# A change to a kernel

A Trainium2 kernel in raw Bass. Each change is traced through the code before it is run; then its result is given, and at the end why.

## The inputs

From the reference program:

~~~python
kernel_name = 'mk_conv_preact_d4_conv_nhwc192_0a1067'
~~~

The reference program's inputs, by name, type and shape:

~~~text
x: float32 [4, 32, 32, 192]
L0_conv_W_in: float32 [192, 768]
L0_conv_conv_w: float32 [384, 1, 3, 3]
L0_conv_conv_b: float32 [384]
L0_conv_W_x: float32 [384, 44]
L0_conv_W_dt: float32 [12, 384]
L0_conv_b_dt: float32 [384]
L0_conv_A_log: float32 [384, 16]
L0_conv_D_param: float32 [384]
L0_conv_W_out: float32 [384, 192]
L0_conv_gamma: float32 [384]
L0_conv_beta: float32 [384]
L1_conv_dw_kernel: float32 [7, 7, 1, 192]
L1_conv_dw_bias: float32 [192]
L1_conv_ln_gamma: float32 [192]
L1_conv_ln_beta: float32 [192]
L1_conv_w0: float32 [192, 768]
L1_conv_b0: float32 [768]
L1_conv_w1: float32 [768, 192]
L1_conv_b1: float32 [192]
L1_conv_gamma: float32 [192]
L2_conv_kernel: float32 [7, 12, 16, 16]
L3_conv_in_proj_w: float32 [899, 192]
L3_conv_conv_w: float32 [512, 1, 3, 3]
L3_conv_conv_b: float32 [512]
L3_conv_dt_bias: float32 [3]
L3_conv_A_log: float32 [12]
L3_conv_Ds: float32 [12]
L3_conv_norm_w: float32 [384]
L3_conv_out_proj_w: float32 [192, 384]
~~~

## The kernel

This version passes the check below. Parts that the changes do not touch are left out, as marked.

~~~python
from contextlib import ExitStack
import concourse.bass as bass
from concourse import mybir
F32 = mybir.dt.float32
BF16 = mybir.dt.bfloat16
U32 = mybir.dt.uint32
ALU = mybir.AluOpType
ACT = mybir.ActivationFunctionType
AX_X = mybir.AxisListType.X
NB, SIDE, C = 4, 32, 192
T = SIDE * SIDE
HALF = 512
CP = 96
CB = C // CP
DI, DB = 384, 3
NS = 16
RANK = 12
MLP, MB = 768, 6
K1 = 7
P3, P7 = SIDE + 2, SIDE + K1 - 1
HD, ND = 3, 4
SB = T // 128
BANK3 = (2, 4, 6, 2, 4)
GUARD = 27.631021115928547
TAPS2 = [(y, x) for y in range(3) for x in range(3) if (y, x) not in ((0, 0), (2, 2))]
TRI = [sum(T - 128 * i for i in range(s)) for s in range(SB + 1)]
ORDER = (0, 1, 3, 2)
TAPS_DVE, TAPS_PE, TAPS_POOL = range(23), range(23, 38), range(38, 49)
PRODUCTS = 8 + 2 * (len(TAPS_POOL) - 1) + 8
class Steps:
    def __init__(self, eng, sem, per_image, image):
        self.eng, self.sem, self.per, self.image, self.n = eng, sem, per_image, image, 0
    def done(self, ins):
        ins.then_inc(self.sem, 1)
        self.n += 1
        self.eng.wait_ge(self.sem, self.image * self.per + self.n)
    def end(self):
        assert self.n == self.per, (self.sem, self.n)
ACT_STEPS, DVE_STEPS, STAGES = 4, 133, 9
def build(nc, x, win, conv0, small0, alog0, wx, wdt, wout, dw1, small1, w0, b0, w1, ke,
          win3, conv3, small3, wz3, wout3, wdt3, ident, group, tri, onehot, out):
    with ExitStack() as ctx:
        def sb(name, shape, dt=F32):
            return ctx.enter_context(nc.sbuf_tensor(name, shape, dt))
        def sem(name):
            return ctx.enter_context(nc.semaphore(name))
        WIN = sb("WIN", [CP, CB, 2 * DI])
        CONV0 = sb("CONV0", [128, DB, 9])
        SMALL0 = sb("SMALL0", [128, 5, DB])
        D4 = sb("D4", [128, DB])
        A0 = sb("A0", [128, DB * NS])
        WX = sb("WX", [128, DB, RANK + 2 * NS])
        WDT = sb("WDT", [RANK, DI])
        WOUT = sb("WOUT", [128, DB, C])
        IDENT = sb("IDENT", [128, 128])
        GROUP = sb("GROUP", [CP, CP])
        TRIM = sb("TRIM", [128, 128])
        ONES = sb("ONES", [128, 128])
        ONEHOT = sb("ONEHOT", [3 * 2 * NS, 2 * NS, 128], BF16)
        GCOL = sb("GCOL", [128, 1])
        MHALF = sb("MHALF", [128, 1])
# ... lines 62 to 66 left out
        DSUM = sb("DSUM", [128, HD])
# ... lines 68 to 70 left out
        STREAM = sb("STREAM", [128, 4 * T])
        X = STREAM[0:CP, 0:2 * T].rearrange("p (c t) -> p c t", c=CB)
        XN = STREAM[0:CP, 2 * T:4 * T].rearrange("p (c t) -> p c t", c=CB)
        WEIGHT = STREAM[:, :].rearrange("p (k t) -> p k t", k=4)
        ST = sb("ST", [CP, CB, 2, 6])
        MV = sb("MV", [CP, CB, 2])
        GS = sb("GS", [CP, CB, 2])
        GM = sb("GM", [CP, CB, 2])
        GV = sb("GV", [CP, CB, 2])
        ARENA = sb("ARENA", [128, 43520])
        def area(at, n, p=128):
            return ARENA[0:p, at:at + n]
        DTU = area(0, 3 * T).rearrange("p (d t) -> p d t", d=DB)
        DTUX = area(0, 4 * T).rearrange("p (d t) -> p d t", d=DB + 1)
        U = area(3072, 3 * T).rearrange("p (d t) -> p d t", d=DB)
        DT = area(6144, 3 * T).rearrange("p (d t) -> p d t", d=DB)
        S = area(9216, 12 * T).rearrange("p (d k t) -> p d k t", d=DB, k=4)
        DEC = area(21504, 8 * T).rearrange("p (s o t) -> p s o t", s=4, o=2)
        RING = area(29696, 8 * T).rearrange("p (s t) -> p s t", s=8)
        NUM = area(37888, 2 * T).rearrange("p (s t) -> p s t", s=2)
        CM = area(39936, T)
        CS = area(40960, T)
        BCS = area(41984, T // 2, 96).bitcast(BF16)
        CM2 = area(42496, T)
        DIAG0 = area(12800, 9 * 128).rearrange("p (d k q) -> p d k q", d=1, k=9)
        PROD0 = area(15104, 2 * T).rearrange("p (s t) -> p s t", s=2)
        PADX = area(9216, DB * P3 * P3).rearrange("p (d h w) -> p d h w", d=DB, h=P3)
        SPA = [area(21504 + i * 3072, 3072) for i in range(5)]
        DTR = area(37888, T, RANK)
        BCF = area(38912, T, 2 * NS)
        BCH = area(39936, T // 2, 2 * NS).bitcast(BF16)
# ... lines 102 to 107 left out
        KE = area(36088, CB * 7 * C, CP).rearrange("p (c k n) -> p c k n", c=CB, k=7)
# ... lines 109 to 122 left out
        XC = area(0, 3 * T).rearrange("p (d t) -> p d t", d=DB)
        BCAT = area(3072, 2 * T).rearrange("p (c t) -> p c t", c=2)
        CCAT = area(5120, 2 * T).rearrange("p (c t) -> p c t", c=2)
        GT = area(7168, TRI[SB])
        DIFF = area(11776, TRI[SB])
        EE = area(16384, 2 * TRI[SB]).rearrange("p (s n) -> p s n", s=2)
        XT = area(25600, 2 * T).rearrange("p (s t) -> p s t", s=2)
        YACC = area(27648, 3 * T).rearrange("p (d t) -> p d t", d=DB)
        XJ = area(30720, ND * T).rearrange("p (k t) -> p k t", k=ND)
        DTS = area(34816, HD * SB)
        CUMS = area(34840, (HD + 1) * SB)
        CUM = area(34864, 3 * T).rearrange("p (d t) -> p d t", d=DB)
        CUMX = area(34864, 4 * T).rearrange("p (d t) -> p d t", d=DB + 1)
# ... lines 136 to 138 left out
        SPREAD = area(7168, 3 * T).rearrange("p (j t) -> p j t", j=HD)
        SPB = [area(22200 + 32 * i, HD * SB) for i in range(6)]
# ... lines 141 to 143 left out
        PS = ctx.enter_context(nc.psum_tensor("PS", [128, 8, HALF], F32))
        def banks(first, n=2, p=128):
            return PS[0:p, first:first + n, :].rearrange("p a n -> p (a n)")
        def inner(pad, k, size=P3):
            o = k // 2
            return pad[:, o:o + SIDE, o:o + SIDE]
        def grid(ap):
            return ap.rearrange("p (h w) -> p h w", h=SIDE)
        def turned(ap):
            return ap.rearrange("p (h w) -> p w h", h=SIDE)
        def sequence(ap, k):
            v = (grid, turned)[k % 2](ap)
            return v[:, ::-1, ::-1] if k >= 2 else v
        weights_in = sem("weights_in")
        x_in = sem("x_in")
        late_weights_in = sem("late_weights_in")
        out_written = sem("out_written")
        consts_ready = sem("consts_ready")
        a_exp_done = sem("a_exp_done")
        stage_done = sem("stage_done")
        settled = sem("settled")
        act_steps = sem("act_steps")
# ... lines 166 to 192 left out
        drive3_ready = sem("drive3_ready")
        h_ready = sem("h_ready")
        hsum_ready = sem("hsum_ready")
        c_row = sem("c_row")
        c_copied = sem("c_copied")
        ch_ready = sem("ch_ready")
        ch_added = sem("ch_added")
        y_out = sem("y_out")
        y_ready = sem("y_ready")
        mean_sum = [sem(f"mean_sum{i}") for i in range(2)]
        centered = [sem(f"centered{i}") for i in range(2)]
        squares = [sem(f"squares{i}") for i in range(3)]
        square_sum = [sem(f"square_sum{i}") for i in range(3)]
        z_ready = [sem(f"z_ready{i}") for i in range(2)]
# ... lines 207 to 221 left out
        products_merged = sem("products_merged")
# ... lines 223 to 235 left out
        xt_ready = sem("xt_ready")
        e_ready = sem("e_ready")
        m_ready = sem("m_ready")
        y3_ready = sem("y3_ready")
        yacc_added = sem("yacc_added")
        x_final = sem("x_final")
        WEIGHTS = [(WIN, win), (CONV0, conv0), (SMALL0, small0), (A0, alog0), (WX, wx), (WDT, wdt), (WOUT, wout),
                   (IDENT, ident), (GROUP, group), (TRIM, tri), (ONEHOT, onehot), (SMALL3, small3), (CONV3, conv3),
                   (SMALL1, small1), (DW1, dw1), (B0, b0)]
        LATE = [(W0, w0), (W1, w1), (KE, ke), (WIN3, win3), (WZ3, wz3), (WOUT3, wout3), (WDT3, wdt3)]
        def whole(ap):
            return ap[tuple(slice(None) for _ in ap.shape)]
        def settle(eng):
            eng.sem_inc(settled, 1)
        def stage_end(eng, b, n):
            settle(eng)
            eng.drain().then_inc(stage_done, 1)
            eng.wait_ge(stage_done, b * (5 * STAGES) + 5 * n)
            settle(eng)
        block = ctx.enter_context(nc.Block())
        @block.sync
        def _(sp):
            for to, of in WEIGHTS:
                sp.dma_start(whole(to), whole(of)).then_inc(weights_in, 16)
            with sp.Fori(0, NB) as b:
                sp.dma_start(X[:, :, :], x[bass.ds(b, 1)].rearrange("o p c t -> (o p) c t")).then_inc(x_in, 16)
                stage_end(sp, b, 1)
                stage_end(sp, b, 2)
                sp.dma_start(X[:, :, :], x[bass.ds(b, 1)].rearrange("o p c t -> (o p) c t")).then_inc(x_in, 16)
                for to, of in LATE:
                    sp.dma_start(to, whole(of)).then_inc(late_weights_in, 16)
                for n in range(3, STAGES):
                    stage_end(sp, b, n)
                sp.wait_ge(x_final, b + 1)
                sp.dma_start(out[bass.ds(b, 1)].rearrange("o p c t -> (o p) c t"), X[:, :, :]).then_inc(out_written, 16)
                sp.wait_ge(out_written, b * 16 + 16)
                settle(sp)
                stage_end(sp, b, STAGES)
        @block.gpsimd
        def _(pool):
            nc.gpsimd.memset(ONES[:, :], 1.0).then_inc(consts_ready, 1)
            nc.gpsimd.memset(GCOL[:, :], GUARD).then_inc(consts_ready, 1)
            nc.gpsimd.memset(MHALF[:, :], -0.5).then_inc(consts_ready, 1)
            nc.gpsimd.memset(EPS5[:, :], 1e-5).then_inc(consts_ready, 1)
            nc.gpsimd.memset(EPS6[:, :], 1e-6).then_inc(consts_ready, 1)
            def diagonals(to, w, blocks, taps, p):
                for d in range(blocks):
                    for i, t in enumerate(taps):
                        ins = nc.gpsimd.tensor_scalar(to[:, d, i, :], IDENT[0:p, 0:p], w(d, t), None, ALU.mult)
                return ins
            pool.wait_ge(weights_in, 16 * len(WEIGHTS))
            with pool.Fori(0, NB) as b:
                nc.gpsimd.memset(PADX[:, :, :, :], 0.0).then_inc(pads_clear, 1)
                diagonals(DIAG0, lambda d, t: CONV0[:, 1, t:t + 1], 1, range(9), 128).then_inc(diags_ready[0], 1)
                def add_products(to, slots, first, base, n, done):
                    pool.wait_ge(prod_first, b * 4 + first)
                    for i in range(base, base + n):
                        pool.wait_ge(prod_ready, b * PRODUCTS + (i + 1))
                        if i > base:
                            pool.wait_ge(prod_used, b * PRODUCTS + (i + 2))
                        nc.gpsimd.tensor_tensor(to, to, slots[:, i % 2, :], ALU.add).then_inc(prod_used, 1)
                    pool.wait_ge(prod_used, b * PRODUCTS + (base + n + 2))
                    pool.sem_inc(done, 1)
                add_products(U[:, 2, :], PROD0, 1, 0, 8, pool_conv_done[0])
                stage_end(pool, b, 1)
                with pool.Fori(0, DB) as d:
                    u0 = b * (DB * NS) + d * NS
                    for n in range(NS):
                        for k in range(3):
                            if k == 0:
                                pool.wait_ge(num_ready, u0 + b + (n + 1))
                            if k % 2 == 0:
                                pool.wait_ge(weight_ready, u0 * 2 + (2 * n + k // 2 + 1))
                            pool.wait_ge(ring_free, u0 * 4 + (4 * n + ORDER.index(k) + 1))
                            slot, weight, num = RING[:, (4 * n + k) % 8, :], WEIGHT[:, k, :], NUM[:, n % 2, :]
                            if k < 2:
                                ins = nc.gpsimd.tensor_tensor(slot, weight, num, ALU.mult)
                            else:
                                ins = nc.gpsimd.tensor_tensor(grid(slot), grid(weight), turned(num), ALU.mult)
                            ins.then_inc(drive_ready, 1)
                stage_end(pool, b, 2)
                diagonals(DIAG1, lambda d, t: DW1[:, d, t:t + 1], CB, TAPS_PE, CP).then_inc(diags_ready[1], 1)
                stage_end(pool, b, 3)
                nc.gpsimd.memset(PAD1[:, :, :, :], 0.0).then_inc(pads_clear, 1)
                for c in range(CB):
                    m = len(TAPS_POOL) - 1
                    add_products(YP1[:, c, :], PROD1, 2 + c, 8 + m * c, m, pool_conv_done[1])
                stage_end(pool, b, 4)
                nc.gpsimd.memset(PAD2[:, :, :, :], 0.0).then_inc(pads_clear, 1)
                diagonals(DIAG3, lambda d, t: CONV3[:, d + 3, t:t + 1], 2, range(9), 128).then_inc(diags_ready[2], 1)
                nc.gpsimd.memset(PAD3[:, :, :, :], 0.0).then_inc(pads_clear, 1)
                stage_end(pool, b, 5)
                add_products(XC[:, 2, :], PROD3, 4, PRODUCTS - 8, 8, pool_conv_done[2])
                stage_end(pool, b, 6)
                stage_end(pool, b, 7)
                with pool.Fori(0, HD) as j:
                    pool.wait_ge(xj_used, b * HD + j + 1)
                    settle(pool)
                    xc = XC[:, bass.ds(j, 1), :].rearrange("p o t -> p (o t)")
                    nc.gpsimd.tensor_copy(XJ[:, 0, :], xc).then_inc(xj_ready, 1)
                    pool.wait_ge(xj_ready, (b * HD + j) * ND + 1)
                    settle(pool)
                    for k in range(1, ND):
# ... lines 339 to 343 left out
        def _(act):
            act.wait_ge(weights_in, 16 * len(WEIGHTS))
            act.wait_ge(consts_ready, 5)
            nc.scalar.activation(A0[:, :], A0[:, :], ACT.Exp).then_inc(a_exp_done, 1)
            nc.scalar.activation(A3[:, :], SMALL3[:, 8:20], ACT.Exp).then_inc(a_exp_done, 1)
            with act.Fori(0, NB) as b:
                st = Steps(act, act_steps, ACT_STEPS, b)
                def softplus(values, biases, scratch, done):
                    t1, t2, t3, t4 = scratch[:4]
                    n = values[0].shape[-1]
                    for i, value in enumerate(values):
                        bias = {} if biases is None else {"bias": biases[:, i:i + 1]}
                        nc.scalar.activation(t3[:, i * n:(i + 1) * n], value, ACT.Relu, **bias)
                        last = nc.scalar.activation(t1[:, i * n:(i + 1) * n], value, ACT.Abs, **bias)
                    st.done(last)
                    st.done(nc.scalar.activation(t1, t1, ACT.Exp, scale=-1.0))
                    nc.scalar.activation(t2, t1, ACT.Ln, bias=1.0)
                    nc.scalar.activation(t4, t1, ACT.Identity, bias=MHALF[:, 0:1], scale=1.0 / 3.0).then_inc(done, 1)
                def group_std(layer):
                    act.wait_ge(gn_var, b * 4 + (layer + 1))
                    nc.scalar.activation(GV[:, :, 0], GV[:, :, 0], ACT.Sqrt, bias=EPS5[0:CP, 0:1]).then_inc(gn_std, 1)
                def layer_std(i, to, sums, n, eps):
                    act.wait_ge(square_sum[i], b + 1)
                    nc.scalar.activation(to, sums, ACT.Sqrt, bias=eps, scale=1.0 / n).then_inc(std_ready[i], 1)
                def products(to, slots, pad, w, taps, k, base):
                    for i, t in enumerate(taps):
                        view = pad[:, t // k:t // k + SIDE, t % k:t % k + SIDE]
                        if i == 0:
                            nc.scalar.activation(grid(to), view, ACT.Copy, scale=w[:, t:t + 1]).then_inc(prod_first, 1)
                            continue
                        n = base + i - 1
                        act.wait_ge(prod_used, b * PRODUCTS + (n + 1))
                        nc.scalar.activation(grid(slots[:, n % 2, :]), view, ACT.Copy, scale=w[:, t:t + 1]).then_inc(prod_ready, 1)
                group_std(0)
                for i in range(DB):
                    act.wait_ge(xval_ready, b * DB + (i + 1))
                    if i == 0:
                        act.wait_ge(pads_clear, b * 4 + 1)
                    nc.scalar.activation(inner(PADX[:, i], 3), grid(banks(2 * i)), ACT.Copy).then_inc(pad_filled, 1)
                act.wait_ge(pad_filled, b * DB + DB)
                products(U[:, 2, :], PROD0, PADX[:, 2], CONV0[:, 2, :], range(9), 3, 0)
                for i in range(DB):
                    act.wait_ge((conv_done, pe_conv_done[0], pool_conv_done[0])[i], b + 1)
                    src = banks(6) if i == 1 else U[:, i, :]
                    nc.scalar.activation(U[:, i, :], src, ACT.Silu, bias=SMALL0[:, 0, i:i + 1]).then_inc(u_ready, 1)
                act.wait_ge(dtr_ready, b + 1)
                nc.scalar.activation(DTR, banks(6, 2, RANK), ACT.Copy).then_inc(dtr_copied, 1)
                act.wait_ge(dtp_ready, b + 1)
                softplus([banks(2), banks(4), banks(6)], SMALL0[:, 1, :], SPA, softplus_logs)
                stage_end(act, b, 1)
                with act.Fori(0, DB) as d:
                    u0 = b * (DB * NS) + d * NS
                    dt = DT[:, bass.ds(d, 1), :].rearrange("p o t -> p (o t)")
                    for n in range(NS):
                        if n % 2 == 0:
                            for m in (n, n + 1):
                                a = A0[:, bass.ds(d * NS + m, 1)]
                                act.wait_ge(decay_free, u0 + (m + 1))
                                settle(act)
                                nc.scalar.activation(DEC[:, m % 4, 0, :], dt, ACT.Exp, scale=a)
                                nc.scalar.activation(DEC[:, m % 4, 1, :].rearrange("p (w h) -> p w h", w=SIDE),
                                                     turned(dt), ACT.Exp, scale=a).then_inc(decay_ready, 1)
                        for k in (0, 2):
                            s = S[:, bass.ds(d, 1), k:k + 2, :].rearrange("p o k t -> p (o k t)")
                            act.wait_ge(drive_ready, u0 * 3 + (3 * n + (2 if k == 0 else 3)))
                            if k == 2:
                                act.wait_ge(drive3_ready, u0 + (n + 1))
                            settle(act)
                            nc.scalar.activation(WEIGHT[:, k:k + 2, :].rearrange("p k t -> p (k t)"), s, ACT.Sigmoid,
                                                 bias=GCOL[:, 0:1], scale=A0[:, bass.ds(d * NS + n, 1)]).then_inc(weight_ready, 1)
                        if n >= 1:
                            act.wait_ge(c_row, u0 + n)
                            act.wait_ge(ch_ready, u0 + n)
                            nc.scalar.activation(CS, banks(6), ACT.Copy).then_inc(c_copied, 1)
                    act.wait_ge(c_row, u0 + NS)
                    act.wait_ge(ch_ready, u0 + NS)
                    nc.scalar.activation(CS, banks(6), ACT.Copy).then_inc(c_copied, 1)
                stage_end(act, b, 2)
                act.wait_ge(centered[0], b + 1)
                nc.scalar.activation(SQ0, Y0.rearrange("p d t -> p (d t)"), ACT.Square).then_inc(squares[0], 1)
                for i in range(DB):
                    act.wait_ge(z_ready[0], b * DB + (i + 1))
                    nc.scalar.activation(Z0[:, i, :], banks((4, 6, 0)[i]), ACT.Silu).then_inc(z_act[0], 1)
# ... lines 427 to 445 left out
                for i in range(5):
                    act.wait_ge(xbc_ready, b * 5 + (i + 1))
                    nc.scalar.activation(inner(PAD3[:, i], 3), grid(banks(BANK3[i])), ACT.Copy).then_inc(pad3_filled, 1)
                act.wait_ge(pad3_filled, b * 5 + 5)
                products(XC[:, 2, :], PROD3, PAD3[:, 2], CONV3[:, 2, :], range(9), 3, PRODUCTS - 8)
# ... lines 451 to 461 left out
                for s in range(SB):
                    act.wait_ge(g_ready, b * SB + (s + 1))
                    nc.scalar.activation(GT[:, TRI[s]:TRI[s + 1]], banks(2 * (s % 4))[:, 128 * s:T], ACT.Copy).then_inc(g_kept, 1)
                stage_end(act, b, 7)
                with act.Fori(0, HD) as j:
# ... lines 467 to 484 left out
        def _(dve):
            dve.wait_ge(a_exp_done, 2)
            dve.wait_ge(weights_in, 16 * len(WEIGHTS))
            nc.vector.tensor_scalar(A0[:, :], A0[:, :], -1.0, None, ALU.mult).then_inc(consts_ready, 1)
            nc.vector.tensor_scalar(A3[:, :], A3[:, :], -1.0, None, ALU.mult).then_inc(consts_ready, 1)
            nc.vector.tensor_scalar(D4[:, :], SMALL0[:, 2, :], 4.0, None, ALU.mult).then_inc(consts_ready, 1)
            nc.vector.tensor_reduce(DSUM[:, :], SMALL3[:, 20:32].rearrange("p (k j) -> p j k", k=ND), AX_X,
                                    ALU.add).then_inc(consts_ready, 1)
            dve.wait_ge(consts_ready, 9)
            with dve.Fori(0, NB) as b:
                st = Steps(dve, dve_steps, DVE_STEPS, b)
                v = nc.vector
                def group_norm(layer, to):
# ... lines 498 to 506 left out
                    v.tensor_copy(GS[:, :, 0], MV[:, :, 0])
                    v.tensor_tensor(GS[:, :, 1], GS[:, :, 1], MV[:, :, 1], ALU.add).then_inc(gn_stats, 1)
                    dve.wait_ge(gn_sums, b * 4 + (layer + 1))
                    st.done(v.tensor_copy(GM[:, :, :].rearrange("p c s -> p (c s)"), banks(0, 1, CP)[:, 0:2 * CB]))
# ... lines 511 to 532 left out
                def softplus(scratch, to):
                    e, log, top, t, mask = scratch[:5]
                    v.tensor_scalar(mask, e, 2.0 ** -8, None, ALU.is_lt)
                    st.done(v.tensor_tensor(t, t, e, ALU.mult))
                    st.done(v.scalar_tensor_tensor(t, t, 1.0, e, ALU.add, ALU.mult))
                    settle(dve)
                    st.done(v.copy_predicated(log, mask.bitcast(U32), t))
                    st.done(v.tensor_tensor(to, log, top, ALU.add))
                def reciprocal_std(i, to):
                    dve.wait_ge(std_ready[i], b + 1)
                    st.done(v.reciprocal(to, to))
# ... lines 544 to 571 left out
                def numerator(n, dtu, wait):
                    dve.wait_ge(b_row, wait)
                    v.tensor_tensor(NUM[:, n % 2, :], dtu.rearrange("p o t -> p (o t)"), banks(4), ALU.mult).then_inc(num_ready, 1)
                numerator(0, DTUX[:, 0:1, :], b * (DB * NS + 2) + 1)
                with dve.Fori(0, DB) as d:
                    u0 = b * (DB * NS) + d * NS
                    def weigh(n):
                        dve.wait_ge(hsum_ready, u0 + (n + 1))
                        dve.wait_ge(c_copied, u0 + (n + 1))
                        if n % 2 == 0:
                            dve.wait_ge(ch_added, (b * DB + d) * (NS // 2) + (n // 2 + 1))
                        v.tensor_tensor((CM, CM2)[n % 2], banks(0), CS, ALU.mult).then_inc(ch_ready, 1)
                    def merge(n):
                        dve.wait_ge(ch_ready, u0 + (n + 2))
                        v.tensor_tensor(CM, CM, CM2, ALU.add).then_inc(products_merged, 1)
                    for n in range(NS):
                        nxt = DTUX[:, bass.ds(d, 1), :] if n < NS - 1 else DTUX[:, bass.ds(d + 1, 1), :]
                        numerator(n + 1, nxt, u0 + 2 * b + (n + 2))
                        for k in ORDER:
                            if k == 0:
                                dve.wait_ge(decay_ready, u0 + (n + 1))
                            if k == 3:
                                dve.wait_ge(drive3_ready, u0 + (n + 2))
                            else:
                                dve.wait_ge(drive_ready, u0 * 3 + (3 * n + k + 4))
                            a, w = DEC[:, n % 4, k // 2, :], RING[:, (4 * n + k) % 8, :]
                            if k % 2:
# ... lines 599 to 601 left out
                            if k == 0:
                                if n >= 1:
                                    weigh(n - 1)
                                dve.wait_ge(weight_ready, u0 * 2 + (2 * n + 2))
                                dve.wait_ge(num_ready, u0 + b + (n + 1))
                                dve.wait_ge(ring_free, u0 * 4 + (4 * n + ORDER.index(3) + 1))
                                v.tensor_tensor(grid(RING[:, (4 * n + 3) % 8, :]), grid(WEIGHT[:, 3, :]),
                                                turned(NUM[:, n % 2, :]), ALU.mult).then_inc(drive3_ready, 1)
                            if k == 1 and n >= 2 and n % 2 == 0:
                                merge(n - 1)
                        dve.wait_ge(h_ready, u0 * 4 + (4 * n + 4))
                        dve.sem_inc(decay_free, 1)
                    weigh(NS - 1)
                    merge(NS - 1)
                    dve.wait_ge(y_out, b * DB + d + 1)
                    yd = Y0[:, bass.ds(d, 1), :].rearrange("p o t -> p (o t)")
                    ud = U[:, bass.ds(d, 1), :].rearrange("p o t -> p (o t)")
                    v.scalar_tensor_tensor(yd, ud, D4[:, bass.ds(d, 1)], banks(2), ALU.mult, ALU.add).then_inc(y_ready, 1)
                stage_end(dve, b, 2)
                dve.wait_ge(x_in, b * 32 + 32)
                for c in range(CB):
                    ins = v.tensor_scalar(XN[:, c, :], X[:, c, :], GM[:, c, 0:1], GV[:, c, 0:1], ALU.subtract, ALU.mult)
                ins.then_inc(xn_again, 1)
                dve.wait_ge(mean_sum[0], b + 1)
# ... lines 626 to 636 left out
                def residual(layer, first=2):
                    dve.wait_ge(layer_out[layer], b + 1)
                    for c in range(CB):
                        ins = v.tensor_tensor(X[:, c, :], X[:, c, :], banks(first + 2 * c, 2, CP), ALU.add)
                        if c == CB - 1 and layer < 3:
                            st.done(ins)
                    return ins
# ... lines 644 to 681 left out
                v.tensor_tensor(SPB[5].rearrange("p (j s) -> p s j", j=HD), banks(0, 1)[:, 0:HD * SB].rearrange("p (s j) -> p s j", j=HD),
                                SMALL3[:, 5:8].unsqueeze(1).to_broadcast([128, SB, HD]), ALU.add).then_inc(dtv_ready, 1)
                dve.wait_ge(softplus_logs3, b + 1)
                softplus(SPB, DTS)
# ... lines 686 to 694 left out
                for j in range(HD):
                    dve.wait_ge(row_ready, b * HD + (j + 1))
                    v.tensor_tensor_scan(CUM[:, j, :], banks(0), SPREAD[:, j, :], 0.0, ALU.add, ALU.max).then_inc(cum_ready, 1)
                    dve.wait_ge(cum_ready, b * HD + (j + 1))
                    diag = SPREAD[:, j, :].rearrange(by_block, s=SB)
# ... lines 700 to 707 left out
                def differences(j):
                    for s in range(SB):
                        cum = CUMX[:, bass.ds(j, 1), 128 * s:T].rearrange("p o t -> p (o t)")
                        ins = v.tensor_scalar(DIFF[:, TRI[s]:TRI[s + 1]], cum, CUMS[:, bass.ds(j * SB + s, 1)], 0.0,
                                              ALU.subtract, ALU.max)
                    ins.then_inc(diff_ready, 1)
# ... lines 714 to 758 left out
        def _(pe):
            pe.wait_ge(weights_in, 16 * len(WEIGHTS))
            pe.wait_ge(consts_ready, 9)
            pe.drain().then_inc(decay_free, 4)
            pe.drain().then_inc(ring_free, 8)
            pe.drain().then_inc(drive_ready, 3)
            pe.drain().then_inc(drive3_ready, 1)
            pe.drain().then_inc(ch_ready, 1)
            pe.drain().then_inc(ch_added, 1)
            pe.drain().then_inc(xj_used, 1)
            pe.drain().then_inc(y3_ready, 2)
            pe.drain().then_inc(xt_ready, 2)
            pe.drain().then_inc(prod_used, 2)
            pe.drain().then_inc(y_ready, 1)
            pe.drain().then_inc(yacc_added, 2)
            with pe.Fori(0, NB) as b:
                def mm(to, w, x, start=True, stop=True):
                    return nc.tensor.matmul(to, w, x, start=start, stop=stop)
                def project(first, p, w, x, kb):
                    for h in range(2):
                        for i in range(kb):
                            ins = mm(PS[0:p, first + h, :], w(i), x(i, h), i == 0, i == kb - 1)
                    return ins
                def cols(ap, h):
                    return ap[:, h * HALF:(h + 1) * HALF]
                def group_sums(layer):
                    pe.wait_ge(gn_stats, b * 4 + (layer + 1))
                    mm(PS[0:CP, 0, 0:2 * CB], GROUP[:, :], GS[:, :, :].rearrange("p c s -> p (c s)")).then_inc(gn_sums, 1)
                def sums(first, p, of, kb):
                    return project(first, p, lambda i: ONES[0:p, 0:p], lambda i, h: cols(of(i), h), kb)
                def diagonal_conv(first, p, diag, pad, taps, k):
                    for h in range(2):
                        for i, t in enumerate(taps):
                            view = pad[:, 16 * h + t // k:16 * h + t // k + 16, t % k:t % k + SIDE]
                            ins = mm(PS[0:p, first + h, :], diag[:, i, :], view, i == 0, i == len(taps) - 1)
                    return ins
                group_sums(0)
                pe.wait_ge(xn_ready[0], b + 1)
                for d in range(DB):
                    project(2 * d, 128, lambda i: WIN[:, i, 128 * d:128 * d + 128],
                            lambda i, h: cols(XN[:, i, :], h), CB).then_inc(xval_ready, 1)
                pe.wait_ge(diags_ready[0], b + 1)
                pe.wait_ge(pad_filled, b * DB + 2)
                diagonal_conv(6, 128, DIAG0[:, 0], PADX[:, 1], range(9), 3).then_inc(pe_conv_done[0], 1)
                pe.wait_ge(u_ready, b * DB + DB)
                project(6, RANK, lambda i: WX[:, i, 0:RANK], lambda i, h: cols(U[:, i, :], h), DB).then_inc(dtr_ready, 1)
                project(0, 2 * NS, lambda i: WX[:, i, RANK:RANK + 2 * NS], lambda i, h: cols(U[:, i, :], h), DB).then_inc(bc_ready, 1)
                pe.wait_ge(dtr_copied, b + 1)
                for d in range(DB):
                    ins = project(2 + 2 * d, 128, lambda i: WDT[:, 128 * d:128 * d + 128], lambda i, h: cols(DTR, h), 1)
                ins.then_inc(dtp_ready, 1)
                pe.wait_ge(bc_split, b + 1)
                stage_end(pe, b, 1)
                def row(first, r):
                    return project(first, 128, lambda i: ONEHOT[:, r, :], lambda i, h: cols(BCS, h), 1)
                row(4, 0).then_inc(b_row, 1)
                pe.wait_ge(num_ready, b * (DB * NS + 1) + 1)
                row(4, 1).then_inc(b_row, 1)
                with pe.Fori(0, DB) as d:
                    u0 = b * (DB * NS) + d * NS
                    def add_products(n):
                        pe.wait_ge(products_merged, (b * DB + d) * (NS // 2) + (n // 2 + 1))
                        if n == 1:
                            pe.wait_ge(y_ready, b * DB + d + 1)
                        for h in range(2):
                            ins = mm(PS[:, 2 + h, :], IDENT[:, :], cols(CM, h), n == 1, n == NS - 1)
                        ins.then_inc(ch_added, 1)
                    for n in range(NS):
                        if n >= 1:
                            pe.wait_ge(c_copied, u0 + n)
                        row(6, NS + n).then_inc(c_row, 1)
                        pe.wait_ge(ch_ready, u0 + (n + 1))
                        for i, k in enumerate(ORDER):
                            pe.wait_ge(h_ready, u0 * 4 + (4 * n + i + 1))
                            state = RING[:, (4 * n + k) % 8, :]
                            for h in range(2):
                                if k < 2:
                                    src = cols(state, h)
                                else:
                                    src = state.rearrange("p (w h) -> p h w", w=SIDE)[:, 16 * h:16 * h + 16, :]
                                ins = mm(PS[:, h, :], IDENT[:, :], src, i == 0, i == 3)
                            ins.then_inc(ring_free, 1)
                            if i == 0:
                                pe.wait_ge(num_ready, u0 + b + (n + 2))
                                row(4, (n + 2) % NS).then_inc(b_row, 1)
                            if i == 1 and n >= 2 and n % 2 == 0:
                                add_products(n - 1)
                        pe.wait_ge(ring_free, u0 * 4 + (4 * n + 12))
                        pe.sem_inc(hsum_ready, 1)
                    add_products(NS - 1)
                    pe.wait_ge(ch_added, (b * DB + d) * (NS // 2) + (NS // 2 + 1))
                    pe.sem_inc(y_out, 1)
                stage_end(pe, b, 2)
                sums(0, 128, lambda i: Y0[:, i, :], DB).then_inc(mean_sum[0], 1)
                pe.wait_ge(xn_again, b + 1)
                for d in range(DB):
                    if d == 2:
                        pe.wait_ge(centered[0], b + 1)
                    project((4, 6, 0)[d], 128, lambda i: WIN[:, i, DI + 128 * d:DI + 128 * d + 128],
                            lambda i, h: cols(XN[:, i, :], h), CB).then_inc(z_ready[0], 1)
                pe.wait_ge(squares[0], b + 1)
                sums(2, 128, lambda i: SQ0[:, i * T:(i + 1) * T], DB).then_inc(square_sum[0], 1)
                def project_out(first, w, of, kb):
                    for c in range(CB):
                        ins = project(first + 2 * c, CP, lambda i: w[:, i, CP * c:CP * c + CP], lambda i, h: cols(of(i), h), kb)
                    return ins
                pe.wait_ge(gated[0], b + 1)
                project_out(2, WOUT, lambda i: Y0[:, i, :], DB).then_inc(layer_out[0], 1)
                stage_end(pe, b, 3)
                pe.wait_ge(late_weights_in, b * (16 * len(LATE)) + 16 * len(LATE))
                group_sums(1)
                pe.wait_ge(xn_ready[1], b + 1)
                pe.wait_ge(diags_ready[1], b + 1)
                for c in range(CB):
# ... lines 873 to 879 left out
                for m in range(MB):
                    if m >= 2:
                        pe.wait_ge(gelu_done, b * MB + (m - 1))
                    project(4 + 2 * (m % 2), 128, lambda i: W0[:, i, 128 * m:128 * m + 128],
                            lambda i, h: cols(Y1[:, i, :], h), CB).then_inc(hidden_ready, 1)
                pe.wait_ge(gelu_done, b * MB + MB)
                project_out(0, W1, lambda i: G1[:, i, :], MB).then_inc(layer_out[1], 1)
# ... lines 887 to 900 left out
                def in3(first, blk):
                    return project(first, 128, lambda i: WIN3[:, i, 128 * blk:128 * blk + 128],
                                   lambda i, h: cols(XN[:, i, :], h), CB)
# ... lines 904 to 911 left out
                def spread_row(j):
                    pe.wait_ge(spread_ready, b * HD + (j + 1))
                    if j >= 1:
                        pe.wait_ge(cum_ready, b * HD + j)
                    sums(0, 128, lambda i: SPREAD[:, j, :], 1).then_inc(row_ready, 1)
# ... lines 917 to 937 left out
                    def outputs(k):
                        h0 = b * 12 + j * 4
                        pe.wait_ge(m_ready, h0 + (k + 1))
                        pe.wait_ge(xt_ready, h0 + (k + 3))
                        pe.wait_ge(yacc_added, h0 + (k + 1))
                        for h in range(2):
                            for s in range(4 * h + 4):
                                lo = max(HALF * h, 128 * s)
                                at = TRI[s] + lo - 128 * s
                                ins = mm(PS[:, 2 * (k % 2) + h, lo - HALF * h:HALF], XT[:, k % 2, 128 * s:128 * s + 128],
                                         EE[:, k % 2, at:at + HALF * (h + 1) - lo], s == 0, s == 4 * h + 3)
                        ins.then_inc(y3_ready, 1)
# ... lines 950 to 963 left out
                for d in range(DB):
                    project((4, 6, 0)[d], 128, lambda i: WZ3[:, i, 128 * d:128 * d + 128],
                            lambda i, h: cols(XN[:, i, :], h), CB).then_inc(z_ready[1], 1)
                pe.wait_ge(squares[2], b + 1)
                sums(2, 128, lambda i: SQ3[:, i * T:(i + 1) * T], DB).then_inc(square_sum[2], 1)
# ... lines 969 to 971 left out
def kernel(**inputs):
# ... lines 973 to 978 left out
    def cols(v, p):
        return np.ascontiguousarray(v.reshape(-1, p).T)
    def rows(w, p):
        return w.reshape(-1, p, w.shape[1]).transpose(1, 0, 2)
    def on_all(v):
        return np.broadcast_to(v.reshape(1, -1), (128, v.size))
# ... lines 985 to 1004 left out
    mult = (k6[:, None] + sign[:, None] * k6[None, :]) % 6 + 6 * (s6[:, None] ^ s6[None, :])
    py, px = np.ones((grp, 7), int), np.ones((grp, 7), int)
# ... lines 1007 to 1017 left out
    def doubled(v):
        return np.concatenate([v[:DI], v[DI:DI + 64], v[DI:DI + 64], v[DI + 64:], v[DI + 64:]], 0)
# ... lines 1020 to 1026 left out
    pick = np.tile(np.eye(2 * NS, dtype=np.float32), (3, 1))
# ... lines 1028 to 1030 left out
    for name in ("x", "win", "conv0", "small0", "alog0", "wx", "wdt", "wout", "dw1", "small1", "w0", "b0", "w1", "ke",
# ... lines 1032 to 1034 left out
        args.append(nc.dram_tensor(f"in_{name}", v.shape, mb.dt.from_np(v.dtype), kind="ExternalInput").ap())
    args.append(nc.dram_tensor("out_x", (NB, CP, CB, T), F32, kind="ExternalOutput").ap())
# ... lines 1037 to 1041 left out
~~~

## The check

Each version is built for the chip and then run in the instruction-level simulator with its race detector on. The run must end, and the outputs must be finite and agree with the reference within bounds. A version can fail by a data race, a semaphore race, a deadlock, NaN or inf, wrong values, a read of memory that it has not written, or a refusal by the build. The simulator fills memory that was never written with NaN and refuses most reads of bytes that still belong to an earlier tile.

## Change 1, to the kernel above

~~~diff
--- before.py
+++ after.py
@@ -49,9 +49,6 @@
         SMALL0 = sb("SMALL0", [128, 5, DB])
         D4 = sb("D4", [128, DB])
         A0 = sb("A0", [128, DB * NS])
-        WX = sb("WX", [128, DB, RANK + 2 * NS])
-        WDT = sb("WDT", [RANK, DI])
-        WOUT = sb("WOUT", [128, DB, C])
         IDENT = sb("IDENT", [128, 128])
         GROUP = sb("GROUP", [CP, CP])
         TRIM = sb("TRIM", [128, 128])
@@ -77,7 +74,7 @@
         GS = sb("GS", [CP, CB, 2])
         GM = sb("GM", [CP, CB, 2])
         GV = sb("GV", [CP, CB, 2])
-        ARENA = sb("ARENA", [128, 43520])
+        ARENA = sb("ARENA", [128, 44544])
         def area(at, n, p=128):
             return ARENA[0:p, at:at + n]
         DTU = area(0, 3 * T).rearrange("p (d t) -> p d t", d=DB)
@@ -92,6 +89,10 @@
         CS = area(40960, T)
         BCS = area(41984, T // 2, 96).bitcast(BF16)
         CM2 = area(42496, T)
+        YD = area(43520, T)
+        WDT = area(43520, DI, RANK)
+        WX = area(43904, DB * (RANK + 2 * NS)).rearrange("p (d n) -> p d n", d=DB)
+        WOUT = area(42512, DB * C).rearrange("p (d n) -> p d n", d=DB)
         DIAG0 = area(12800, 9 * 128).rearrange("p (d k q) -> p d k q", d=1, k=9)
         PROD0 = area(15104, 2 * T).rearrange("p (s t) -> p s t", s=2)
         PADX = area(9216, DB * P3 * P3).rearrange("p (d h w) -> p d h w", d=DB, h=P3)
@@ -156,6 +157,8 @@
             return v[:, ::-1, ::-1] if k >= 2 else v
         weights_in = sem("weights_in")
         x_in = sem("x_in")
+        step_weights_in = sem("step_weights_in")
+        wout_in = sem("wout_in")
         late_weights_in = sem("late_weights_in")
         out_written = sem("out_written")
         consts_ready = sem("consts_ready")
@@ -196,8 +199,7 @@
         c_row = sem("c_row")
         c_copied = sem("c_copied")
         ch_ready = sem("ch_ready")
-        ch_added = sem("ch_added")
-        y_out = sem("y_out")
+        yd_added = sem("yd_added")
         y_ready = sem("y_ready")
         mean_sum = [sem(f"mean_sum{i}") for i in range(2)]
         centered = [sem(f"centered{i}") for i in range(2)]
@@ -239,7 +241,7 @@
         y3_ready = sem("y3_ready")
         yacc_added = sem("yacc_added")
         x_final = sem("x_final")
-        WEIGHTS = [(WIN, win), (CONV0, conv0), (SMALL0, small0), (A0, alog0), (WX, wx), (WDT, wdt), (WOUT, wout),
+        WEIGHTS = [(WIN, win), (CONV0, conv0), (SMALL0, small0), (A0, alog0),
                    (IDENT, ident), (GROUP, group), (TRIM, tri), (ONEHOT, onehot), (SMALL3, small3), (CONV3, conv3),
                    (SMALL1, small1), (DW1, dw1), (B0, b0)]
         LATE = [(W0, w0), (W1, w1), (KE, ke), (WIN3, win3), (WZ3, wz3), (WOUT3, wout3), (WDT3, wdt3)]
@@ -259,9 +261,12 @@
                 sp.dma_start(whole(to), whole(of)).then_inc(weights_in, 16)
             with sp.Fori(0, NB) as b:
                 sp.dma_start(X[:, :, :], x[bass.ds(b, 1)].rearrange("o p c t -> (o p) c t")).then_inc(x_in, 16)
+                sp.dma_start(WX, whole(wx)).then_inc(step_weights_in, 16)
+                sp.dma_start(WDT, whole(wdt)).then_inc(step_weights_in, 16)
                 stage_end(sp, b, 1)
                 stage_end(sp, b, 2)
                 sp.dma_start(X[:, :, :], x[bass.ds(b, 1)].rearrange("o p c t -> (o p) c t")).then_inc(x_in, 16)
+                sp.dma_start(WOUT, whole(wout)).then_inc(wout_in, 16)
                 for to, of in LATE:
                     sp.dma_start(to, whole(of)).then_inc(late_weights_in, 16)
                 for n in range(3, STAGES):
@@ -313,6 +318,17 @@
                             else:
                                 ins = nc.gpsimd.tensor_tensor(grid(slot), grid(weight), turned(num), ALU.mult)
                             ins.then_inc(drive_ready, 1)
+                        if n >= 3 and n % 2:
+                            pool.wait_ge(products_merged, (b * DB + d) * (NS // 2) + (n // 2))
+                            if n == 3:
+                                pool.wait_ge(y_ready, b * DB + d + 1)
+                                settle(pool)
+                                ud = U[:, bass.ds(d, 1), :].rearrange("p o t -> p (o t)")
+                                ins = nc.gpsimd.scalar_tensor_tensor(YD, ud, D4[:, bass.ds(d, 1)], CM, ALU.mult, ALU.add)
+                            else:
+                                pool.wait_ge(yd_added, (b * DB + d) * (NS // 2 - 1) + (n // 2))
+                                ins = nc.gpsimd.tensor_tensor(YD, YD, CM, ALU.add)
+                            ins.then_inc(yd_added, 1)
                 stage_end(pool, b, 2)
                 diagonals(DIAG1, lambda d, t: DW1[:, d, t:t + 1], CB, TAPS_PE, CP).then_inc(diags_ready[1], 1)
                 stage_end(pool, b, 3)
@@ -394,6 +410,10 @@
                 with act.Fori(0, DB) as d:
                     u0 = b * (DB * NS) + d * NS
                     dt = DT[:, bass.ds(d, 1), :].rearrange("p o t -> p (o t)")
+                    def copy_row(n):
+                        act.wait_ge(c_row, u0 + (n + 1))
+                        act.wait_ge(ch_ready, u0 + (n + 2))
+                        nc.scalar.activation(CS, banks(6), ACT.Copy).then_inc(c_copied, 1)
                     for n in range(NS):
                         if n % 2 == 0:
                             for m in (n, n + 1):
@@ -411,13 +431,9 @@
                             settle(act)
                             nc.scalar.activation(WEIGHT[:, k:k + 2, :].rearrange("p k t -> p (k t)"), s, ACT.Sigmoid,
                                                  bias=GCOL[:, 0:1], scale=A0[:, bass.ds(d * NS + n, 1)]).then_inc(weight_ready, 1)
-                        if n >= 1:
-                            act.wait_ge(c_row, u0 + n)
-                            act.wait_ge(ch_ready, u0 + n)
-                            nc.scalar.activation(CS, banks(6), ACT.Copy).then_inc(c_copied, 1)
-                    act.wait_ge(c_row, u0 + NS)
-                    act.wait_ge(ch_ready, u0 + NS)
-                    nc.scalar.activation(CS, banks(6), ACT.Copy).then_inc(c_copied, 1)
+                            if k == 0 and n >= 1:
+                                copy_row(n - 1)
+                    copy_row(NS - 1)
                 stage_end(act, b, 2)
                 act.wait_ge(centered[0], b + 1)
                 nc.scalar.activation(SQ0, Y0.rearrange("p d t -> p (d t)"), ACT.Square).then_inc(squares[0], 1)
@@ -578,11 +594,11 @@
                     def weigh(n):
                         dve.wait_ge(hsum_ready, u0 + (n + 1))
                         dve.wait_ge(c_copied, u0 + (n + 1))
-                        if n % 2 == 0:
-                            dve.wait_ge(ch_added, (b * DB + d) * (NS // 2) + (n // 2 + 1))
-                        v.tensor_tensor((CM, CM2)[n % 2], banks(0), CS, ALU.mult).then_inc(ch_ready, 1)
+                        if n % 2 == 0 and n > 0:
+                            dve.wait_ge(yd_added, (b * DB + d) * (NS // 2 - 1) + n // 2 + 1)
+                        v.tensor_tensor((CM, CM2)[n % 2], banks(2 * (n % 2)), CS, ALU.mult).then_inc(ch_ready, 1)
                     def merge(n):
-                        dve.wait_ge(ch_ready, u0 + (n + 2))
+                        dve.wait_ge(ch_ready, u0 + (n + 3))
                         v.tensor_tensor(CM, CM, CM2, ALU.add).then_inc(products_merged, 1)
                     for n in range(NS):
                         nxt = DTUX[:, bass.ds(d, 1), :] if n < NS - 1 else DTUX[:, bass.ds(d + 1, 1), :]
@@ -613,10 +629,11 @@
                         dve.sem_inc(decay_free, 1)
                     weigh(NS - 1)
                     merge(NS - 1)
-                    dve.wait_ge(y_out, b * DB + d + 1)
+                    dve.wait_ge(products_merged, (b * DB + d) * (NS // 2) + NS // 2)
+                    dve.wait_ge(yd_added, (b * DB + d) * (NS // 2 - 1) + NS // 2)
+                    settle(dve)
                     yd = Y0[:, bass.ds(d, 1), :].rearrange("p o t -> p (o t)")
-                    ud = U[:, bass.ds(d, 1), :].rearrange("p o t -> p (o t)")
-                    v.scalar_tensor_tensor(yd, ud, D4[:, bass.ds(d, 1)], banks(2), ALU.mult, ALU.add).then_inc(y_ready, 1)
+                    v.tensor_tensor(yd, YD, CM, ALU.add).then_inc(y_ready, 1)
                 stage_end(dve, b, 2)
                 dve.wait_ge(x_in, b * 32 + 32)
                 for c in range(CB):
@@ -763,8 +780,8 @@
             pe.drain().then_inc(ring_free, 8)
             pe.drain().then_inc(drive_ready, 3)
             pe.drain().then_inc(drive3_ready, 1)
-            pe.drain().then_inc(ch_ready, 1)
-            pe.drain().then_inc(ch_added, 1)
+            pe.drain().then_inc(ch_ready, 2)
+            pe.drain().then_inc(yd_added, 1)
             pe.drain().then_inc(xj_used, 1)
             pe.drain().then_inc(y3_ready, 2)
             pe.drain().then_inc(xt_ready, 2)
@@ -801,6 +818,7 @@
                 pe.wait_ge(pad_filled, b * DB + 2)
                 diagonal_conv(6, 128, DIAG0[:, 0], PADX[:, 1], range(9), 3).then_inc(pe_conv_done[0], 1)
                 pe.wait_ge(u_ready, b * DB + DB)
+                pe.wait_ge(step_weights_in, b * 32 + 32)
                 project(6, RANK, lambda i: WX[:, i, 0:RANK], lambda i, h: cols(U[:, i, :], h), DB).then_inc(dtr_ready, 1)
                 project(0, 2 * NS, lambda i: WX[:, i, RANK:RANK + 2 * NS], lambda i, h: cols(U[:, i, :], h), DB).then_inc(bc_ready, 1)
                 pe.wait_ge(dtr_copied, b + 1)
@@ -816,13 +834,6 @@
                 row(4, 1).then_inc(b_row, 1)
                 with pe.Fori(0, DB) as d:
                     u0 = b * (DB * NS) + d * NS
-                    def add_products(n):
-                        pe.wait_ge(products_merged, (b * DB + d) * (NS // 2) + (n // 2 + 1))
-                        if n == 1:
-                            pe.wait_ge(y_ready, b * DB + d + 1)
-                        for h in range(2):
-                            ins = mm(PS[:, 2 + h, :], IDENT[:, :], cols(CM, h), n == 1, n == NS - 1)
-                        ins.then_inc(ch_added, 1)
                     for n in range(NS):
                         if n >= 1:
                             pe.wait_ge(c_copied, u0 + n)
@@ -836,18 +847,13 @@
                                     src = cols(state, h)
                                 else:
                                     src = state.rearrange("p (w h) -> p h w", w=SIDE)[:, 16 * h:16 * h + 16, :]
-                                ins = mm(PS[:, h, :], IDENT[:, :], src, i == 0, i == 3)
+                                ins = mm(PS[:, 2 * (n % 2) + h, :], IDENT[:, :], src, i == 0, i == 3)
                             ins.then_inc(ring_free, 1)
                             if i == 0:
                                 pe.wait_ge(num_ready, u0 + b + (n + 2))
                                 row(4, (n + 2) % NS).then_inc(b_row, 1)
-                            if i == 1 and n >= 2 and n % 2 == 0:
-                                add_products(n - 1)
                         pe.wait_ge(ring_free, u0 * 4 + (4 * n + 12))
                         pe.sem_inc(hsum_ready, 1)
-                    add_products(NS - 1)
-                    pe.wait_ge(ch_added, (b * DB + d) * (NS // 2) + (NS // 2 + 1))
-                    pe.sem_inc(y_out, 1)
                 stage_end(pe, b, 2)
                 sums(0, 128, lambda i: Y0[:, i, :], DB).then_inc(mean_sum[0], 1)
                 pe.wait_ge(xn_again, b + 1)
@@ -863,6 +869,7 @@
                         ins = project(first + 2 * c, CP, lambda i: w[:, i, CP * c:CP * c + CP], lambda i, h: cols(of(i), h), kb)
                     return ins
                 pe.wait_ge(gated[0], b + 1)
+                pe.wait_ge(wout_in, b * 16 + 16)
                 project_out(2, WOUT, lambda i: Y0[:, i, :], DB).then_inc(layer_out[0], 1)
                 stage_end(pe, b, 3)
                 pe.wait_ge(late_weights_in, b * (16 * len(LATE)) + 16 * len(LATE))
~~~

### Trace

1. Hunks in order.
 - WX, WDT and WOUT leave their own SBUF tensors. ARENA grows from 43520 to 44544 columns.
 - New ARENA views: YD 43520–44544, WDT 43520–43904, WX 43904–44036, WOUT 42512–43088 (inside CM2, 42496–43520).
 - Semaphores `step_weights_in`, `wout_in` and `yd_added` appear; `ch_added` and `y_out` go.
 - WEIGHTS loses three entries. SP loads WX and WDT at each image start, and WOUT after stage 2.
 - Pool accumulates CM into YD at odd n from 3.
 - ACT: `copy_row(n - 1)` moves between the k=0 and k=2 sigmoids; the tail is `copy_row(NS - 1)`.
 - DVE: `weigh` reads `banks(2 * (n % 2))`, its CM wait is on `yd_added`, the merge target is n + 3, and the final add is YD + CM.
 - PE: `ch_ready` starts at 2 and `yd_added` at 1. `add_products`, its `ch_added` wait and `y_out` are removed. State sums alternate banks 0–1 and 2–3. Two weight waits are added.

2. Space. Removed per partition: 132·4 + 384·4 + 576·4 = 4368 bytes. Added: 4096. The total shrinks.

3. Weights in the arena. WX and WDT are written by SP before `stage_end(sp, b, 1)`. PE reads them after `pe.wait_ge(step_weights_in, b * 32 + 32)`, the full total of both DMAs, so sharing one semaphore is sound. YD over them is written only in stage 2. At b=1 the reload follows stage 9, while YD is last read in stage 2. The old arena ended at 43520, so no other view reaches above it. Closed.

4. WOUT over CM2. The last CM2 read is `merge(15)` in stage 2, and the DMA follows `stage_end(sp, b, 2)`. PE waits `wout_in` at b·16+16. Whether a LATE destination or a stage 3 buffer covers 42512–43088 depends on left-out lines; nothing is claimed.

5. State banks. Is bank 0 or 2 overwritten before `weigh` has read it? PE at n waits `ch_ready >= u0 + (n + 1)`. With the start value 2, weigh(n-2) brings it to u0+2+(n-1) = u0+n+1. At n=0, 1 of d=0 the start value suffices. At n=5, 6 means weigh(3) is done, and it read banks 2–3, which are the ones rewritten. At d=1, n=0, u0=16: 17 means weigh(14) of d=0, bank 0. NS is even, so parity carries across d. Closed by that wait.

6. CM, CM2 and YD. Merges occur at n=2,4,…,14 and once at the end: 8 per d, matching `* (NS // 2)`. Merge(1) waits `ch_ready` u0+4, that is, weigh(1). Pool adds at n=3,5,…,15: 7 per d, matching `NS // 2 - 1`. Weigh(2) waits `yd_added` 2 = 1+1, Pool's first add; weigh(14) waits 8 = 1+7. Pool at n=5 waits 2, its own previous add, so the YD read-modify-write has a semaphore, which the Trainium skill asks for where it says program order alone does not order the Q7 cores. The final DVE add waits 8 merges and `yd_added` 8. At d=1 Pool's n=3 write of YD waits `y_ready` 2, the DVE read of d=0. Weigh(0) of d=1 overwrites CM after the final add on the same DVE queue, with waited scans in between. Counts agree.

7. New Pool operands: YD, U, D4 and CM are all SBUF, so the ban on PSUM for GpSimd is kept. D4 and U are written before the stage 1 barrier. Whether `nc.gpsimd.scalar_tensor_tensor` builds is not settled by the Trainium skill or the printed lines; it stays a small risk.

8. Deadlock by the moved copy? At n=3 ACT's `copy_row(2)` waits `ch_ready` u0+4, weigh(1), which DVE does in its n=2 trip. Weigh(1) needs c_copied 2, copy_row(1) in ACT's n=2 trip. Pool at n=3 waits merge(1), in DVE's n=2 trip. Weigh(2) at DVE n=3 waits Pool's n=3 add, which needs the second sigmoid of n=3, which needs Pool n=2 and drive3 of n=2. Every edge goes back; no cycle.

9. CS. `copy_row(n)` waits `ch_ready` u0+n+2, weigh(n-1), the previous reader of CS. At d=1, n=0: 18 means weigh(15). Closed.

10. Bank 6, the C row. PE writes it with `row(6, NS + n).then_inc(c_row, 1)`, and ACT reads it with `activation(CS, banks(6), ACT.Copy)`. The guard against overwriting is
 `if n >= 1: pe.wait_ge(c_copied, u0 + n)`.
For n=1…15 it asks for copy_row(n-1). At n=0 it is absent. For d=0 the stage 1 barrier covers it. For d=1, does anything hold PE's row(6, 16) until copy_row(15) of d=0 has read row 31?
 Before the change PE ended each d with `add_products(NS - 1)`, which waited `products_merged` of the last merge, hence weigh(15), hence c_copied 16. Those lines are removed.

11. What PE waits for now between row(6, 31) at d=0, n=15 and row(6, 16) at d=1:
 - `ch_ready` 16: weigh(13).
 - `h_ready` 61…64: the four scans of n=15. DVE runs weigh(14) in the k=0 part of that trip, and it needs c_copied 15, copy_row(14). Weigh(15) is after the scans.
 - `num_ready` 17: numerator(16), at the start of DVE's n=15 trip.
 - `ring_free`: PE's own matmuls.
 Then `pe.sem_inc(hsum_ready, 1)`, and the next trip begins with row(6, 16).
 ACT issues copy_row(15) after its second sigmoid of n=15. The last scan depends, through Pool's k=2 product, on that sigmoid's `weight_ready`, but not on the copy after it. No chain contains c_copied 16.

12. Could timing or the loop close it? The scans of n=15 that follow weigh(14) run while ACT copies, so the copy probably finishes first, but that is duration, not order. `pe.Fori` is PE's own loop and carries no printed barrier; stage_end comes after all DB trips. So the ACT read of banks 6–7 and the PE write to them are unordered at d=0→1, in the first image. The Trainium skill's PSUM page says a TensorE write and a ScalarE read on the same bank and quadrant must be kept apart by a semaphore.

13. Other effects of the removed `y_out`: bank 2 is covered by step 5, CM by step 6, and row 4 of the next d keeps its `num_ready` wait. Only bank 6 lost its guard.

14. Weighing. Steps 10–12 give an access pair that nothing orders, present on every schedule in the sense of ordering, at the first d boundary. Values would likely still be right by timing, so a race report comes before wrong values. The Pool operation's legality and the hidden late areas are lesser possibilities. Forecast: a data race on PSUM bank 6 between PE's C row for the next d and ACT's last copy.

Verdict before the run: it fails with a data race (chance of passing: 7 in 100).

### Result

The version was refused by the build.

~~~text
ValueError: I-351: Engine Pool is invalid for TensorScalarPtr instruction. Must be DVE. A scalar_tensor_tensor runs only on the Vector engine (DVE), and the compiler refuses the program. Use nc.vector.scalar_tensor_tensor
  line 1044, in kernel: build(nc, *args)
  line 279, in build: @block.gpsimd
  line 327, in _: ins = nc.gpsimd.scalar_tensor_tensor(YD, ud, D4[:, bass.ds(d, 1)], CM, ALU.mult, ALU.add)
~~~

## Trying a fix

The build refuses `nc.gpsimd.scalar_tensor_tensor` in the Pool block: that instruction exists only on DVE. Change 1 moved the `D4` term there for n = 3; step 7 left its legality open. Pool already builds `tensor_scalar` with a pointer scalar in `diagonals`, so the term can remain on Pool as a product followed by the ordinary CM add. The add reads YD written by the product, so a `yd_added` wait must separate them. Each d then gives 8 increments instead of 7: one product and seven adds, and every target must follow. No other printed Pool line uses the refused operation. The refusal hides the fault of steps 10 to 12: at n = 0, `row(6, NS + n)` lacks a `c_copied` wait. It is mended too, by making that wait unconditional.

~~~diff
--- before.py
+++ after.py
@@ -325,9 +325,7 @@
                                 settle(pool)
                                 ud = U[:, bass.ds(d, 1), :].rearrange("p o t -> p (o t)")
-                                ins = nc.gpsimd.scalar_tensor_tensor(YD, ud, D4[:, bass.ds(d, 1)], CM, ALU.mult, ALU.add)
-                            else:
-                                pool.wait_ge(yd_added, (b * DB + d) * (NS // 2 - 1) + (n // 2))
-                                ins = nc.gpsimd.tensor_tensor(YD, YD, CM, ALU.add)
-                            ins.then_inc(yd_added, 1)
+                                nc.gpsimd.tensor_scalar(YD, ud, D4[:, bass.ds(d, 1)], None, ALU.mult).then_inc(yd_added, 1)
+                            pool.wait_ge(yd_added, (b * DB + d) * (NS // 2) + (n // 2 + 1))
+                            nc.gpsimd.tensor_tensor(YD, YD, CM, ALU.add).then_inc(yd_added, 1)
                 stage_end(pool, b, 2)
                 diagonals(DIAG1, lambda d, t: DW1[:, d, t:t + 1], CB, TAPS_PE, CP).then_inc(diags_ready[1], 1)
@@ -596,5 +594,5 @@
                         dve.wait_ge(c_copied, u0 + (n + 1))
                         if n % 2 == 0 and n > 0:
-                            dve.wait_ge(yd_added, (b * DB + d) * (NS // 2 - 1) + n // 2 + 1)
+                            dve.wait_ge(yd_added, (b * DB + d) * (NS // 2) + n // 2 + 2)
                         v.tensor_tensor((CM, CM2)[n % 2], banks(2 * (n % 2)), CS, ALU.mult).then_inc(ch_ready, 1)
                     def merge(n):
@@ -631,5 +629,5 @@
                     merge(NS - 1)
                     dve.wait_ge(products_merged, (b * DB + d) * (NS // 2) + NS // 2)
-                    dve.wait_ge(yd_added, (b * DB + d) * (NS // 2 - 1) + NS // 2)
+                    dve.wait_ge(yd_added, (b * DB + d) * (NS // 2) + NS // 2 + 1)
                     settle(dve)
                     yd = Y0[:, bass.ds(d, 1), :].rearrange("p o t -> p (o t)")
@@ -836,6 +834,5 @@
                     u0 = b * (DB * NS) + d * NS
                     for n in range(NS):
-                        if n >= 1:
-                            pe.wait_ge(c_copied, u0 + n)
+                        pe.wait_ge(c_copied, u0 + n)
                         row(6, NS + n).then_inc(c_row, 1)
                         pe.wait_ge(ch_ready, u0 + (n + 1))
~~~

With the start value 1, the first product brings `yd_added` to 2, which the n = 3 add awaits; weigh(2) awaits 3, and weigh(14) and the final add await 9. At d = 1, PE waits for 16 copies, and copy_row(15) needs only weigh(14) and row 31, so no cycle arises. Remaining risks are the overlap of WOUT with areas on left-out lines, and a register-held scalar on Pool's `tensor_scalar`. Chance of passing: 77 in 100.

The patched version passed the check.

The run confirms that the build takes Pool's `tensor_scalar` and that the version passes; it was not run on a chip. The patch cures the refusal and keeps the change, at one more Pool instruction per d. The `c_copied` hunk was not tested alone. "must separate them" is too strong for a chip: product and add both start at partition 0. "needs only weigh(14) and row 31" omits ACT's earlier sigmoids of n = 15.

## Why change 1 failed

The deciding rule is the message's own: a `scalar_tensor_tensor` runs only on the Vector engine. Before the change the D·u term was such an instruction in the DVE block, on `v`, and the engine it stood on protected it. For the C row in bank 6, the Trainium skill's PSUM page asks for a semaphore between the engines; the removed `add_products(NS - 1)` had supplied that order.

On a chip. The build refuses this version, so no program exists and nothing reaches a chip.

The trace in hindsight. Step 7 raised the right doubt and weighed it too low. It checked the operands' memory and called the rest "a small risk". The printed code gave a hint, not the rule: every Pool compute call printed in the passing kernel is `memset`, `tensor_copy`, `tensor_scalar` or `tensor_tensor`, while `scalar_tensor_tensor` appears only on `v`.

Step 14 then ranked the race first, although the build comes before the simulator, so any build refusal is met earlier. Its forecast of a data race, and the verdict's, named the wrong failure.

The race of steps 10 to 12 was not run. By the printed waits it stands, and the patched version closes it: PE waits `c_copied` at `u0 + n` for every n, which at d = 1, n = 0 is 16, all the copies of d = 0.

The counts in steps 2, 5, 6, 9 and 11 hold on recounting. Step 6 leans too far on the skill, though: the "GPSIMD Engine Reference" page asks for a wait where a different core wrote the partitions. YD starts at partition 0 in every add, so each core reads back its own.

To carry over. When a change moves an operation to another engine, check that the engine accepts that very instruction, not only its operands' memory; here a `scalar_tensor_tensor` on Pool is refused. Settle such a doubt before naming a race as the result: if the build refuses, no race is ever reported.
